# A change to a kernel

A Trainium2 kernel in raw Bass for eight cores. Each change is traced through the code before it is run; then its result is given, and at the end why.

## The inputs

From the reference program:

~~~python
kernel_name = 'mk_seq_preln_d1_jaxref_1024_73b811'
def setup_inputs(seed: int = 0):
    np.random.seed(seed)
    _w = jnp.asarray
    def _L0_attn_setup():
        import jax, jax.numpy as jnp
        import numpy as np
        B, S, D = (2, 2048, 1024)
        H, DH = (16, 64)
        WINDOW = 128
        key = jax.random.key(seed)
        k1, k2, k3 = jax.random.split(key, 3)
        x = jax.random.normal(k1, (B, S, D), dtype=jnp.float32)
        w_qkv = jax.random.normal(k2, (D, 3 * D), dtype=jnp.float32) * (1.0 / np.sqrt(D))
        w_out = jax.random.normal(k3, (D, D), dtype=jnp.float32) * (1.0 / np.sqrt(D))
        return {'x': x, 'w_qkv': w_qkv, 'w_out': w_out}
    _L0_attn_in = _L0_attn_setup()
    def _L0_ffn_setup():
        import jax, jax.numpy as jnp
        import numpy as np
        QB = 127.0
        EPS = 1e-05
        def _ste(x, q):
            return x + jax.lax.stop_gradient(q - x)
        def bitlinear(x, W, b):
            w_scale = jnp.clip(jnp.mean(jnp.abs(W)), EPS, None)
            Wq = _ste(W, jnp.clip(jnp.round(W / w_scale), -1.0, 1.0) * w_scale)
            x_scale = jnp.clip(jnp.max(jnp.abs(x), axis=-1, keepdims=True), EPS, None)
            xq = _ste(x, jnp.clip(jnp.round(x * (QB / x_scale)), -QB - 1.0, QB) * (x_scale / QB))
            return jnp.einsum('bnd,hd->bnh', xq, Wq) + b
        key = jax.random.key(seed)
        k0, k1, k2 = jax.random.split(key, 3)
        B, N, D = (8, 4096, 1024)
        H = int(D * 4.0)
        x = jax.random.normal(k0, (B, N, D), dtype=jnp.float32)
        W1 = jax.random.normal(k1, (H, D), dtype=jnp.float32) * 0.02
        b1 = jnp.zeros((H,), dtype=jnp.float32)
        W2 = jax.random.normal(k2, (D, H), dtype=jnp.float32) * 0.02
        b2 = jnp.zeros((D,), dtype=jnp.float32)
        return {'x': x, 'W1': W1, 'b1': b1, 'W2': W2, 'b2': b2}
    _L0_ffn_in = _L0_ffn_setup()
    _d = {
        "L0_attn_x": _L0_attn_in["x"],
        "L0_attn_w_qkv": _L0_attn_in["w_qkv"],
        "L0_attn_w_out": _L0_attn_in["w_out"],
        "L0_ffn_W1": _L0_ffn_in["W1"],
        "L0_ffn_b1": _L0_ffn_in["b1"],
        "L0_ffn_W2": _L0_ffn_in["W2"],
        "L0_ffn_b2": _L0_ffn_in["b2"],
    }
    _x0 = _d["L0_attn_x"]
    _d["L0_attn_x"] = jax.random.normal(jax.random.fold_in(jax.random.key(seed), 1), (16, 2048, 1024), dtype=_x0.dtype)
    del _x0
    return _d
~~~

## The kernel

This version passes the check below. Parts that the changes do not touch are left out, as marked.

~~~python
import numpy as np
import ml_dtypes
from contextlib import ExitStack
import concourse.bass as bass
import concourse.mybir as mybir
from concourse.bass_utils import run_bass_kernel_spmd
F32 = mybir.dt.float32
BF16 = mybir.dt.bfloat16
F16 = mybir.dt.float16
F8 = mybir.dt.float8e4
AF = mybir.ActivationFunctionType
ALU = mybir.AluOpType
AX = mybir.AxisListType
B, S, D = 16, 2048, 1024
NCORES = 8
SEQ_PC = B // NCORES
T = 128
TPS = S // T
DC = D // 128
HN, DH = 16, 64
HF = 4096
NEG = -1.0e9
RND = 1536.0
RNW = 192.0
BIG = 3.0e38
_SB_BASE = 16640
_SB_TOP = 229376
# ... lines 28 to 33 left out
def _build(nt):
    ntok = nt * T
    nstep = 4 * nt
    nc = bass.Bass("TRN2", target_bir_lowering=False)
    x_d = nc.dram_tensor("xc", [ntok, D], F32, kind="ExternalInput").ap()
    wqkv_d = nc.dram_tensor("wqkv", [D, 3 * D], F32, kind="ExternalInput").ap()
    wout_d = nc.dram_tensor("wout", [D, D], F32, kind="ExternalInput").ap()
    w1_d = nc.dram_tensor("w1t", [D, HF], F32, kind="ExternalInput").ap()
    w2_d = nc.dram_tensor("w2t", [HF, D], F32, kind="ExternalInput").ap()
    b1_d = nc.dram_tensor("b1", [HF], F32, kind="ExternalInput").ap()
    b2_d = nc.dram_tensor("b2", [D], F32, kind="ExternalInput").ap()
    identb_d = nc.dram_tensor("identb", [128, 128], BF16, kind="ExternalInput").ap()
    masks_d = nc.dram_tensor("masks", [128, 384], F32, kind="ExternalInput").ap()
    y_d = nc.dram_tensor("y", [ntok, D], F32, kind="ExternalOutput").ap()
    x1_d = nc.dram_tensor("x1sp", [ntok, D], F32, kind="Internal").ap()
# ... lines 49 to 56 left out
    identb = sb("identb", 128, BF16)
    masks = sb("masks", 384, F32)
# ... lines 59 to 68 left out
    fhc = [sb("fhc0", 8, F32), sb("fhc1", 8, F32)]
# ... lines 70 to 76 left out
    wqkv = sb("wqkv_sb", DC * 3 * D, BF16)
# ... lines 78 to 82 left out
    xlnT = [sb("xlnT%d" % i, D, BF16) for i in range(2)]
# ... lines 84 to 88 left out
    PT = [sb("PT%d" % i, D, BF16) for i in range(2)]
    attn = sb("attn", D, BF16)
    attnT = sb("attnT", D, BF16)
    stg = [sb("stg%d" % i, D, F32) for i in range(2)]
# ... lines 93 to 103 left out
    hb = [sb("hb%d" % i, 512, F32) for i in range(4)]
    assert cur[0] <= A1, cur[0]
    cur[0] = A1
    hq = sb("hq", HF, F16)
    hqT = sb("hqT", HF, BF16)
    assert cur[0] <= A2
    x1r = [xr[2], xr[3], xr[4], xr[0]]
    xcb = stg[0:2]
    xq = xln.bitcast(F16)
    xqT = xlnT[0]
    yb = msc
    b1q = sb("b1q", D, F32, at=tern_at)
    xqb = xln
    hqb = hq.bitcast(BF16)
    with ExitStack() as ctx:
        def ps(name, n, dt):
            return ctx.enter_context(nc.psum_tensor(name, [128, n], dt)).ap()
        sc = [ps("sc0", 512, F32), ps("sc1", 512, F32)]
        av = ps("av", 1024, F32)
        fb = [ps("f0", 512, F32), ps("f1", 512, F32)]
        tb = [ps("tA", 1024, BF16), ps("tB", 1024, BF16)]
        tbf = [tb[0].bitcast(F32), tb[1].bitcast(F32)]
        SEMS = []
        def sem(name):
            s = _Sem(name)
            s.h = ctx.enter_context(nc.semaphore(name))
            SEMS.append(s)
            return s
        ESEM = {"pe": sem("sP"), "dve": sem("sV"), "act": sem("sA"),
                "pool": sem("sG")}
        d_const = sem("dC")
        d_bias = [sem("dB%d" % i) for i in range(5)]
        d_xlnT = [sem("dU%d" % i) for i in range(2)]
        d_at = sem("dA")
        d_wst = [sem("dW%d" % i) for i in range(16)]
        d_x = [sem("dX%d" % i) for i in range(5)]
        d_stg = [sem("dS%d" % i) for i in range(6)]
        d_sp = [sem("dP%d" % i) for i in range(5)]
        d_x1 = [sem("dL%d" % i) for i in range(4)]
        d_y = [sem("dY%d" % i) for i in range(2)]
        d_xt = sem("dT")
        d_tq = [sem("dQ%d" % i) for i in range(4)]
        QUEUE = {"pe": [], "dve": [], "act": [], "pool": [], "sp": []}
        def op(q, fn, waits=(), sig=True):
            s = ESEM[q] if sig else None
            QUEUE[q].append(([w for w in waits if w is not None], fn, s, 1))
            if s is None:
                return None
            s.n += 1
            return (s, s.n)
        def dma(q, out, in_, s, waits=()):
            QUEUE[q].append((
                [w for w in waits if w is not None],
                lambda e: e.dma_start(out=out, in_=in_), s, 16))
            s.n += 16
            return (s, s.n)
        def dma_tr(out, in_, s, waits=()):
            o = out.rearrange("p (c k) -> p c k", c=8)
            QUEUE["sp"].append((
                [w for w in waits if w is not None],
                lambda e: e.dma_start_transpose(out=o, in_=in_), s, 16))
            s.n += 16
            return (s, s.n)
        def mm(out, lhsT, rhs, start, stop, waits=(), sig=False):
            return op("pe", lambda e: e.matmul(out=out, lhsT=lhsT, rhs=rhs,
                                               start=start, stop=stop),
                      waits, sig)
        def tr(out, in_, ident, waits=(), sig=False):
            return op("pe", lambda e: e.transpose(out=out, in_=in_,
                                                  identity=ident), waits, sig)
        def act(out, in_, func, waits=(), bias=None, scale=None, accum=None):
            kw = {}
            if bias is not None:
                kw["bias"] = bias
            if scale is not None:
                kw["scale"] = scale
            if accum is not None:
                kw["accum_out"] = accum
            return op("act", lambda e: e.activation(out=out, in_=in_, func=func,
                                                    **kw), waits)
        def ts(q, out, in0, s1, s2, op0, op1=None, waits=()):
            if op1 is None:
                return op(q, lambda e: e.tensor_scalar(
# ... lines 187 to 190 left out
        def tt(q, out, in0, in1, o, waits=()):
            return op(q, lambda e: e.tensor_tensor(out=out, in0=in0, in1=in1,
                                                   op=o), waits)
        def stt(out, in0, s, in1, op0, op1, waits=(), accum=None):
            if accum is None:
                return op("dve", lambda e: e.scalar_tensor_tensor(
                    out=out, in0=in0, scalar=s, in1=in1, op0=op0, op1=op1),
                    waits)
            return op("dve", lambda e: e.scalar_tensor_tensor(
                out=out, in0=in0, scalar=s, in1=in1, op0=op0, op1=op1,
                accum_out=accum), waits)
# ... lines 202 to 205 left out
        def recip(out, in_, waits=()):
            return op("dve", lambda e: e.reciprocal(out=out, in_=in_), waits)
        def vcopy(out, in_, waits=()):
            return op("dve", lambda e: e.tensor_copy(out=out, in_=in_), waits)
        def memset(q, ap_, val, waits=()):
            return op(q, lambda e: e.memset(ap_, val), waits)
        tk = {}
        def tok(*key):
            return tk.get(key if len(key) > 1 else key[0])
        tfree = [None, None]
        tturn = [0]
        def tbank():
            i = tturn[0]
            tturn[0] = 1 - i
            return i
        k1 = memset("pool", c_eps, 1e-5)
        k1 = memset("pool", c_rnd, RND)
        tk["konst"] = k1
        def load_x(t):
            s = t % 5
            tk["x", t] = dma("sp", xr[s], x_d[t * T:(t + 1) * T, :], d_x[s],
                             [tok("spill", t - 5), tok("sq", t - 5)])
# ... lines 228 to 240 left out
        npc = len(pieces)
        piece_ld = {}
        def piece_load(i):
            src, dst, key = pieces[i]
            piece_ld[i] = dma("sp", wst[i % 16], src, d_wst[i % 16],
                              [tok("cast", i - 16)])
        def piece_cast(i):
            src, dst, key = pieces[i]
            w = [piece_ld[i]]
            if i % 2 == 0:
                v = vcopy(dst, wst[i % 16], w)
                tk[key + ("v",)] = v
            else:
                v = act(dst, wst[i % 16], AF.Copy, w)
                tk[key + ("a",)] = v
            tk["cast", i] = v
        for i in range(8):
            piece_load(i)
            if i == 3:
                load_x(1)
        def ln1_stats(t):
            x = xr[t % 5]
            c = lnc[t % 2]
            a = None
            for h in range(2):
                a = op("dve", lambda e, o=c[:, 6 * h:6 * h + 6],
                       i=x[:, h * 512:(h + 1) * 512]: e.bn_stats(out=o, in_=i),
                       [tok("x", t), tok("xln", t - 2), tok("ln", t - 2)])
            tk["mv", t] = op("dve", lambda e: e.bn_aggr(
                out=c[:, 12:14], in_=c[:, 0:12]), [a])
        def ln1_rstd(t):
            c = lnc[t % 2]
            b = act(c[:, 14:15], c[:, 13:14], AF.Ln,
                    [tok("mv", t), tok("konst")], bias=c_eps)
            tk["ln", t] = act(c[:, 15:16], c[:, 14:15], AF.Exp, [b],
                              scale=-0.5)
        def ln1_nmr(t):
            c = lnc[t % 2]
            tk["nmr", t] = op("dve", lambda e: e.scalar_tensor_tensor(
                out=c[:, 16:17], in0=c[:, 12:13], scalar=-1.0,
                in1=c[:, 15:16], op0=ALU.mult, op1=ALU.mult), [tok("ln", t)])
        def xln_(t):
            c = lnc[t % 2]
            tk["xln", t] = ts("pool", xln, xr[t % 5], c[:, 15:16], c[:, 16:17],
                              ALU.mult, ALU.add,
                              [tok("nmr", t), tok("ln", t), tok("x", t),
                               tok("xlnT", t - 1)])
        def x_pe(t):
            b = tbank()
            for c in range(DC):
                tk["X", t] = tr(tb[b][:, c * 128:(c + 1) * 128],
                                xln[:, c * 128:(c + 1) * 128], identb,
                                [tok("xln", t), tfree[b], tok("cb")]
                                if c == 0 else (), sig=(c == DC - 1))
            tk["xlnT", t] = tfree[b] = act(xlnT[t % 2], tb[b], AF.Copy,
                                           [tok("X", t)])
        def x_tr(t):
            tk["xlnT", t] = dma_tr(xlnT[t % 2], xln, d_xlnT[t % 2],
                                   [tok("xln", t), tok("V", t - 2, 1)])
        ffree = [None, None]
        def qk_pe(t, g, half):
            p = None
            w = [tok("xlnT", t), ffree[half], tok("w", g, "v"),
                 tok("w", g, "a")]
            for pr in range(4):
                col = g * D + (half * 4 + pr) * 128
                for c in range(DC):
                    p = mm(fb[half][:, pr * 128:(pr + 1) * 128],
                           wqkv[:, c * 3 * D + col:c * 3 * D + col + 128],
                           xlnT[t % 2][:, c * 128:(c + 1) * 128],
                           c == 0, c == DC - 1, w, sig=(pr == 3 and c == 7))
                    w = ()
            tk["QK"[g], t, half] = p
        def qk_ev(t, g, half):
            if g == 0:
                dst = qT[t % 2][:, half * 512:(half + 1) * 512]
            else:
                o = (t % 3) * D + half * 512
                dst = kT[:, o:o + 512]
            ffree[half] = act(dst, fb[half], AF.Copy,
                              [tok("QK"[g], t, half),
                               tok("S", 4 * (t - 2) + 3)])
            tk["qT" if g == 0 else "kT", t, half] = ffree[half]
        def v_pe(t, half):
            w = [tok("xlnT", t), ffree[half], tok("w", 2, "v"),
                 tok("w", 2, "a")]
            p = None
            for c in range(DC):
                o = c * 3 * D + 2 * D + half * 512
                p = mm(fb[half], xlnT[t % 2][:, c * 128:(c + 1) * 128],
                       wqkv[:, o:o + 512], c == 0, c == DC - 1,
                       w if c == 0 else (), sig=(c == DC - 1))
            tk["V", t, half] = p
        def v_ev(t, half):
            ffree[half] = act(vh[t % 3][:, half * 512:(half + 1) * 512],
                              fb[half], AF.Copy,
                              [tok("V", t, half), tok("AV", 4 * (t - 2) + 3)])
            tk["vh", t, half] = ffree[half]
        kT4 = kT.rearrange("p (s r k) -> p s r k", s=3, r=8)
        def keys_of(t, pr, lo):
            if t % TPS == 0:
                return kT4[lo:lo + 64, t % 3, pr, :]
            s = t % 3
            if s == 0:
                return kT4[lo:lo + 64, 0:3:2, pr, :]
            return kT4[lo:lo + 64, s - 1:s + 1, pr, :]
        def s_pe(j):
            t, c = j // 4, j % 4
            n = 128 if t % TPS == 0 else 256
            w = [tok("qT", t, c // 2), tok("kT", t, c // 2), tok("TTR", j - 1)]
            p = None
            for pp in range(2):
                pr = 2 * c + pp
                for o in range(2):
                    p = mm(sc[o][:, pp * 256:pp * 256 + n],
                           qT[t % 2][64 * o:64 * o + 64,
                                     pr * 128:(pr + 1) * 128],
                           keys_of(t, pr, 64 * o), True, True, w,
                           sig=(pp == 1 and o == 1))
                    w = ()
            tk["S", j] = p
        def ttr(j):
            t, c = j // 4, j % 4
            first = t % TPS == 0
            n = 128 if first else 256
            if first:
                m = masks[:, 128:256]
            elif t % 3 == 0:
                m = masks[:, 128:384]
            else:
                m = masks[:, 0:256]
            v = None
            w = [tok("S", j), tok("cm"), tok("EXP", j - 2), tok("EXP", 4 * (t - 2) + 3)]
            for pp in range(2):
                for o in range(2):
                    hh = pp * 2 + o
                    col = 4 * c + hh
                    v = op("dve", lambda e, i=sc[o][:, pp * 256:pp * 256 + n],
                           u=msc[j % 2][:, hh * 256:hh * 256 + n],
                           a=cells[t % 2][:, col:col + 1]:
                           e.tensor_tensor_reduce(
                               out=u, in0=i, in1=m, scale=-0.125, scalar=BIG,
                               op0=ALU.add, op1=ALU.min, accum_out=a), w)
                    tk["ttr", j, hh] = v
                    w = ()
            tk["TTR", j] = v
        def ex(j, hh):
            t, c = j // 4, j % 4
            n = 128 if t % TPS == 0 else 256
            col = 4 * c + hh
            cl = cells[t % 2]
            v = act(probs[j % 2][:, hh * 256:hh * 256 + n],
                    msc[j % 2][:, hh * 256:hh * 256 + n], AF.Exp,
                    [tok("ttr", j, hh), tok("T", j - 2), tok("rcp", t - 2, 1)],
                    bias=cl[:, col:col + 1], scale=-1.0,
                    accum=cl[:, 16 + col:17 + col])
            if hh == 3:
                tk["EXP", j] = v
# ... lines 399 to 445 left out
        def norm(t, half):
            cl = cells[t % 2]
            a = recip(cl[:, 32 + 8 * half:40 + 8 * half],
                      cl[:, 16 + 8 * half:24 + 8 * half],
                      [tok("EXP", 4 * t + 2 * half + 1)])
            tk["rcp", t, half] = a
            r = cl[:, 32 + 8 * half:40 + 8 * half]
            tk["N", t, half] = tt(
                "dve",
                attn[:, half * 512:(half + 1) * 512].rearrange(
                    "p (h d) -> p h d", h=8),
                av[:, half * 512:(half + 1) * 512].rearrange(
                    "p (h d) -> p h d", h=8),
                r.unsqueeze(2).to_broadcast([128, 8, 64]), ALU.mult,
                [a, tok("AV", 4 * t + 2 * half + 1), tok("attnT", t - 1)])
        def at_tr(t):
            tk["attnT", t] = dma_tr(attnT, attn, d_at,
                                    [tok("N", t, 0), tok("N", t, 1),
                                     tok("O", t - 1, 1)])
        def o_pe(t, half, dst, free):
            w = [tok("attnT", t), free, tok("w", 3, "v"), tok("w", 3, "a")]
            p = None
            for c in range(DC):
                o = c * D + half * 512
                p = mm(dst, attnT[:, c * 128:(c + 1) * 128], wout[:, o:o + 512],
                       c == 0, c == DC - 1, w if c == 0 else (),
                       sig=(c == DC - 1))
            tk["O", t, half] = p
# ... lines 474 to 480 left out
        def ln2_sum(t):
# ... lines 482 to 484 left out
            tk["nmean", t] = ts("dve", nmean[:, t:t + 1],
                                rsum[:, 2 * t:2 * t + 1], -1.0 / D, None,
                                ALU.mult, waits=[a])
        def ln2_sq(t):
            tk["sq", t] = act(junk, xr[t % 5], AF.Square,
                              [tok("R", t, 0), tok("R", t, 1),
                               tok("nmean", t), tok("sq", t - 1)],
                              bias=nmean[:, t:t + 1],
                              accum=ssq[:, t:t + 1])
        def spill(t):
            tk["spill", t] = dma("pool", x1_d[t * T:(t + 1) * T, :], xr[t % 5],
                                 d_sp[t % 5],
                                 [tok("R", t, 0), tok("R", t, 1)])
# ... lines 498 to 512 left out
        task_ld = {}
        def task_src(kind, i):
            if kind in ("a1", "q1"):
                return w1_d[(i // 4) * 128:(i // 4 + 1) * 128,
                            (i % 4) * D:(i % 4 + 1) * D]
            return w2_d[i * 128:(i + 1) * 128, :]
        def slot(n):
            return n % 6 if n < 96 else n % 2
        last_user = {}
        prior = {}
        for n in range(ntask):
            prior[n] = last_user.get(slot(n))
            last_user[slot(n)] = n
        def task_load(n):
            kind, i = tasks[n]
            k = slot(n)
            task_ld[n] = dma("sp", stg[k], task_src(kind, i), d_stg[k],
                             [tok("task", prior[n]), tok("w", 3, "a"),
                              tok("w", 3, "v")])
        def scale_sum(g):
            tk["wsum", g] = red(wsc[:, 10 + g:11 + g],
                                absc[:, 32 * g:32 * g + 32],
                                ALU.add, [tok("absa", g), tok("absv", g)])
        def scale_pe(g):
            b = tbank()
            p = mm(tbf[b][:, 0:1], ones, wsc[:, 10 + g:11 + g], True, True,
                   [tok("wsum", g), tfree[b], tok("ones")], sig=True)
# ... lines 540 to 544 left out
            tk["thr", g] = ts("dve", wsc[:, o + 3:o + 4], wsc[:, o:o + 1],
                              1.0 / 127.0, None, ALU.mult, waits=[a])
        def task_pool(n):
            kind, i = tasks[n]
# ... lines 549 to 553 left out
        def task_run(n):
            kind, i = tasks[n]
            s = stg[slot(n)]
            g = 0 if kind[1] == "1" else 1
            if kind[0] == "a":
                a = absc[:, 32 * g + i:32 * g + i + 1]
                if i % 2 == 0:
                    v = red(a, s, ALU.add, [task_ld[n]], absv=True)
                    tk["absv", g] = v
                else:
                    v = act(s, s, AF.Abs, [task_ld[n]], accum=a)
                    tk["absa", g] = v
                tk["task", n] = v
            else:
                if g == 0:
                    o = (i // 4) * HF + (i % 4) * D
                    dst = W1q[:, o:o + D]
                else:
                    dst = W2q[:, i * D:(i + 1) * D]
                w = tern[i % 2]
                v = ts("dve", w, w, RNW + 1.0, RNW - 1.0, ALU.min, ALU.max,
                       [tok("task", n)])
                v = op("dve", lambda e: e.tensor_scalar(
                    out=dst, in0=w, scalar1=-RNW, scalar2=None, op0=ALU.add,
                    saturate=False),
                    [v, tok("w", 3, "a"), tok("w", 3, "v")]
                    + [tok("task", k) for k in range(90, 96) if g == 1])
                tk["ternq", i % 2] = v
                tk["wq", g] = v
# ... lines 583 to 589 left out
        def load_bias(i):
# ... lines 591 to 597 left out
            tk["b1", i] = dma("sp", b1s[i],
                              b1_d[i * D:(i + 1) * D].partition_broadcast(128),
                              d_bias[i], w)
        def front_pool(t, waits=()):
            tk["xc", t] = ts("pool", xcb[t % 2], x1r[t % 4], 1.0,
                             nmean[:, t:t + 1], ALU.mult, ALU.add,
                             waits=[tok("x1", t), tok("nmean", t),
                                    tok("xq", t - 2)] + list(waits))
        def add_bias(t):
            x = x1r[t % 4]
            tk["xbias", t] = tt("pool", x, x, b2b, ALU.add,
                                [tok("b2"), tok("xc", t)])
        def front_max(t):
            c = fqc[t % 2]
            a = red(c[:, 0:1], xcb[t % 2], ALU.max,
                    [tok("xc", t), tok("hb", t - 2, 7)], absv=True)
            a = ts("dve", c[:, 1:2], c[:, 0:1], rstd2[:, t:t + 1], 1e-5,
                   ALU.mult, ALU.max, [a, tok("rstd2", t)])
            r = recip(c[:, 2:3], c[:, 1:2], [a])
            r = ts("dve", c[:, 3:4], c[:, 2:3], rstd2[:, t:t + 1], 127.0,
                   ALU.mult, ALU.mult, [r])
            tk["sq1", t] = r
            tk["dq", t] = ts("dve", c[:, 4:5], c[:, 1:2], wsc[:, 3:4], None,
                             ALU.mult, waits=[a, tok("thr", 0)])
        def front_q(t):
            c = fqc[t % 2]
            a = ts("dve", xq, xcb[t % 2], c[:, 3:4], RND,
                   ALU.mult, ALU.add,
                   [tok("sq1", t), tok("xqT", t - 1) if t else tok("xlnT", nt - 1)])
            tk["xq", t] = ts("dve", xqb, xq, -RND, None, ALU.add, waits=[a])
        def xt(t):
            tk["xqT", t] = dma_tr(xqT, xqb, d_xt,
                                  [tok("xq", t), tok("W1", t - 1, 7),
                                   tok("V", nt - 2, 1)])
        ub = [sc[0], sc[1], fb[0], fb[1]]
        ufree = [None] * 4
        def ubank(t, u):
            return (2, 3, 2, 3, 2, 3, 0, 1)[u] if t == 0 else u % 4
        def w1_pe(t, u):
            b = ubank(t, u)
            w = [tok("xqT", t), ufree[b], tok("wq", 0)]
            p = None
            for c in range(DC):
                o = c * HF + u * 512
                p = mm(ub[b], xqT[:, c * 128:(c + 1) * 128],
                       W1q[:, o:o + 512], c == 0, c == DC - 1,
                       w if c == 0 else (), sig=(c == DC - 1))
            tk["W1", t, u] = p
        def pre_gelu(t, u):
            c = fqc[t % 2]
            b = ubank(t, u)
            tk["hb", t, u] = ufree[b] = stt(
                hb[u % 4], ub[b], c[:, 4:5], b1s[u // 2][:, (u % 2) * 512:(u % 2 + 1) * 512],
                ALU.mult, ALU.add,
                [tok("W1", t, u), tok("dq", t), tok("b1", u // 2),
                 tok("V", nt - 1, 1),
                 tok("gelu", t, u - 4) if u >= 4 else tok("gelu", t - 1, u + 4)])
        def gelu(t, u):
            tk["gelu", t, u] = act(
                hbuf[:, u * 512:(u + 1) * 512], hb[u % 4], AF.Gelu,
                [tok("hb", t, u), tok("V", nt - 1, 1), tok("hmax", t - 1, u // 2),
                 tok("rnd", t - 1, u // 2)])
        def hmax(t, r):
            tk["hmax", t, r] = red(
                fhc[t % 2][:, r:r + 1], hbuf[:, r * 1024:(r + 1) * 1024],
                ALU.max, [tok("gelu", t, 2 * r + 1), tok("out", t - 2)],
                absv=True)
        def fh(t):
# ... lines 666 to 669 left out
            tk["fh", t] = ts("dve", c[:, 6:7], c[:, 5:6], 127.0, None,
                             ALU.mult, waits=[r])
            tk["s2", t] = ts("dve", c[:, 7:8], c[:, 4:5], wsc[:, 8:9], None,
                             ALU.mult, waits=[a, tok("thr", 1)])
        def rnd(t, r):
            tk["rnd", t, r] = act(
                hq[:, r * 1024:(r + 1) * 1024],
                hbuf[:, r * 1024:(r + 1) * 1024], AF.Identity,
                [tok("fh", t), tok("hqT", t - 1, r), tok("O", nt - 1, 1)],
                bias=c_rnd, scale=fhc[t % 2][:, 6:7])
        def unoff(t, r):
            tk["hq", t, r] = ts("dve", hqb[:, r * 1024:(r + 1) * 1024],
                                hq[:, r * 1024:(r + 1) * 1024], -RND, None,
                                ALU.add, waits=[tok("rnd", t, r)])
        def tq(t, r):
            tk["hqT", t, r] = dma_tr(hqT[:, r * 1024:(r + 1) * 1024],
                                     hqb[:, r * 1024:(r + 1) * 1024], d_tq[r],
                                     [tok("hq", t, r), tok("W2", t - 1)])
        def w2_pe(t, k0, k1):
            p = None
            for k in range(k0, k1):
                w = []
                if k == 0:
                    w = [tok("out", t - 1), tok("wq", 1)]
                if k % 8 == 0:
                    w = w + [tok("hqT", t, k // 8)]
                for n in range(2):
                    p = mm(av[:, n * 512:(n + 1) * 512],
                           hqT[:, k * 128:(k + 1) * 128],
                           W2q[:, k * D + n * 512:k * D + (n + 1) * 512],
                           k == 0, k == 31, w, sig=(k == 31 and n == 1))
                    w = ()
            if k1 == 32:
                tk["W2", t] = p
        def out(t):
            tk["out", t] = stt(yb[t % 2], av, fhc[t % 2][:, 7:8], x1r[t % 4],
                               ALU.mult, ALU.add,
                               [tok("W2", t), tok("s2", t), tok("xbias", t),
                                tok("y", t - 2), tok("EXP", nstep - 1)])
            tk["y", t] = dma("sp", y_d[t * T:(t + 1) * T, :], yb[t % 2],
                             d_y[t % 2], [tok("out", t)])
        ln1_stats(0)
        ln1_rstd(0)
        ln1_nmr(0)
        xln_(0)
        x_pe(0)
        for i in range(8, 12):
            piece_load(i)
        dma("sp", masks, masks_d, d_const, [tk["cb"]])
        tk["cm"] = (d_const, d_const.n)
        for i in range(8):
            piece_cast(i)
        ln1_stats(1)
        ln1_rstd(1)
        ln1_nmr(1)
        xln_(1)
        x_pe(1)
        for i in range(12, 24):
            piece_load(i)
            if i == 15:
                load_x(2)
        load_x(3)
        for i in range(8, 16):
            piece_cast(i)
        for g in range(2):
            for h in range(2):
                qk_pe(0, g, h)
                qk_ev(0, g, h)
        for i in range(24, npc):
            piece_load(i)
        for i in range(16, 24):
            piece_cast(i)
        s_pe(0)
        ttr(0)
        for h in range(2):
            v_pe(0, h)
            v_ev(0, h)
        for hh in range(4):
            ex(0, hh)
        load_x(4)
        at_step = [[] for _ in range(nstep)]
        n = 0
        for j in range(4, nstep):
            k = 1
            if j < 40 and j % 3 == 0:
                k = 2
            elif 40 <= j < 80 and j % 8 == 5:
                k = 2
            for _ in range(k):
                if n < ntask:
                    at_step[j].append(n)
                    n += 1
        assert n == ntask
        assert max(j for j in range(nstep) if at_step[j]) <= nstep - 10
        step_of = {n: j for j in range(nstep) for n in at_step[j]}
        sum_step = {step_of[31] + 1: 0, step_of[91] + 1: 1}
        to_load = list(range(ntask))
        def fill(t, c, h):
            last = t + 1 == nt
            if c == 2 and t >= 1:
                def res():
                    ffree[h] = resid(t - 1, h, fb[h])
                return (lambda: o_pe(t - 1, h, fb[h], ffree[h])), res
            if c == 2:
                return None, None
            if not last:
                if c < 2:
                    return ((lambda: qk_pe(t + 1, c, h)),
                            (lambda: qk_ev(t + 1, c, h)))
                return (lambda: v_pe(t + 1, h)), (lambda: v_ev(t + 1, h))
            u = {0: 0, 1: 2, 3: 4}[c] + h
            def mms():
                ufree[2 + h] = ffree[h]
                w1_pe(0, u)
            def ev():
# ... lines 785 to 789 left out
        for j in range(nstep):
            t, c = j // 4, j % 4
            f1, e1 = fill(t, c, 0)
            f2, e2 = fill(t, c, 1)
            nxt = j + 1 < nstep
            mine = at_step[j]
            late = t == nt - 1
            if j == 3:
                tk["ones"] = memset("pool", ones, 1.0,
                                    [tok("w", 3, "a"), tok("w", 3, "v")])
            while j >= 2 and to_load and (prior[to_load[0]] is None or
                               tok("task", prior[to_load[0]]) is not None):
                task_load(to_load.pop(0))
            for n in at_step[j + 1] if nxt else ():
                if tasks[n][0][0] == "q":
                    task_pool(n)
            if c == 1 and 2 <= t and t + 3 < nt:
                load_x(t + 3)
            if nxt:
                s_pe(j + 1)
                ttr(j + 1)
            if prev_ev is not None:
                prev_ev()
            if c == 3 and t >= 1:
                ln2_sum(t - 1)
                spill(t - 1)
            if nxt:
                ex(j + 1, 0)
                ex(j + 1, 1)
            if c == 0 and t >= 2:
                ln2_sq(t - 2)
            if c == 2 and t + 2 < nt:
                ln1_rstd(t + 2)
            if f1 is not None:
                f1()
                e1() if c != 2 and not late else None
            for n in mine:
                if tasks[n][0][0] == "a":
                    task_run(n)
            if c == 1:
                for n in mine:
                    if tasks[n][0][0] == "q":
# ... lines 832 to 835 left out
            if j >= 1:
                av_pe(j - 1)
            if c == 0 and t >= 1:
                norm(t - 1, 1)
                at_tr(t - 1)
            if c == 2 and f1 is not None:
                e1()
            if c == 2:
                norm(t, 0)
                if t + 2 < nt:
                    ln1_nmr(t + 2)
                    xln_(t + 2)
                    x_tr(t + 2)
            t_pe(j)
            pt_ev(j, on_act=((c == 2 and any(tasks[n][0][0] == "q"
                                             for n in mine))
                             or (late and c < 2)))
            if late and c != 2:
                e1()
            if f2 is not None:
                f2()
            prev_ev = e2
            if c != 1:
                for n in mine:
                    if tasks[n][0][0] == "q":
                        task_run(n)
            if c == 1 and t + 2 < nt:
                ln1_stats(t + 2)
            if j in sum_step:
                scale_sum(sum_step[j])
            if j - 1 in sum_step:
                scale_pe(sum_step[j - 1])
            if j < 2:
                for i in range(24 + 4 * j, 28 + 4 * j):
                    piece_cast(i)
            if t == nt - 3 and c == 3:
                load_x1(0)
                load_bias(0)
            if t == nt - 2:
                if c == 0:
                    ln2_rstd(0, nt - 4)
                    front_pool(0, [tok("task", n) for n in
                                   range(ntask - 2, ntask)])
                if c == 1:
# ... lines 880 to 888 left out
            if late:
                if c == 1:
                    load_x1(2)
                if c == 2:
                    for u in range(4):
                        gelu(0, u)
                if c == 3:
                    front_max(1)
                    front_q(1)
        ufree[0] = ufree[1] = tok("TTR", nstep - 1)
        lt = nt - 1
        av_pe(nstep - 1)
        for u in (4, 5):
            pre_gelu(0, u)
        norm(lt, 1)
        at_tr(lt)
        for u in (6, 7):
            w1_pe(0, u)
            pre_gelu(0, u)
        xt(1)
        hmax(0, 0)
        hmax(0, 1)
        for u in range(4, 8):
            gelu(0, u)
        hmax(0, 2)
        hmax(0, 3)
        fh(0)
        for h in range(2):
            o_pe(lt, h, av[:, h * 512:(h + 1) * 512], tok("N", lt, 1))
        for r in range(4):
            rnd(0, r)
        for u in range(4):
            w1_pe(1, u)
            pre_gelu(1, u)
# ... lines 923 to 927 left out
        for h in range(2):
            resid(lt, h, av[:, h * 512:(h + 1) * 512])
        ln2_sum(lt)
        for t in (lt - 1, lt):
            ln2_sq(t)
        spill(lt)
        tk["out", -1] = tok("R", lt, 1)
        add_bias(0)
        add_bias(1)
        front_pool(2)
        add_bias(2)
        for it in range(nt):
            if it >= 1:
                for r in range(4):
                    tq(it, r)
                out(it - 1)
            if it + 3 < nt:
                load_x1(it + 3)
            if it + 1 < nt:
                for u in range(8):
# ... lines 948 to 951 left out
                    if u % 2 == 1 and u >= 3:
                        hmax(it + 1, u // 2 - 1)
                hmax(it + 1, 3)
                fh(it + 1)
                for r in range(4):
                    rnd(it + 1, r)
                    unoff(it + 1, r)
            if it == 1:
                ln2_rstd(nt - 4, nt)
            if it == 0:
                front_max(2)
                front_q(2)
            if it + 2 < nt:
                xt(it + 2)
                if it + 3 < nt:
                    front_pool(it + 3)
                    add_bias(it + 3)
                    front_max(it + 3)
                    front_q(it + 3)
            w2_pe(it, 0, 32)
        out(nt - 1)
        QUEUE["sp"].append(([tok("y", nt - 2), tok("y", nt - 1)], None, None, 0))
        def run(q):
            def body(eng):
                seen = {}
                for waits, fn, s, amt in QUEUE[q]:
                    for ws, val in waits:
                        if val > 0 and seen.get(ws.name, 0) < val:
                            eng.wait_ge(ws.h, val)
                            seen[ws.name] = val
                    if fn is None:
                        continue
                    ins = fn(eng)
                    if s is not None:
                        ins.then_inc(s.h, amt)
# ... lines 987 to 996 left out
    identb = np.eye(128, dtype=ml_dtypes.bfloat16)
# ... lines 998 to 1001 left out
    masks = np.concatenate([m_prev, m_cur, m_prev], axis=1)
    return identb, np.ascontiguousarray(masks)
_NC_CACHE = {}
# ... lines 1005 to 1007 left out
    wqkv = np.ascontiguousarray(np.asarray(L0_attn_w_qkv, dtype=np.float32))
# ... lines 1009 to 1013 left out
    identb, masks = _consts()
    nt = SEQ_PC * TPS
    if nt not in _NC_CACHE:
# ... lines 1017 to 1031 left out
~~~

## The check

Each version is built for the chip and then run in the instruction-level simulator with its race detector on. The run must end, and the outputs must be finite and agree with the reference within bounds. A version can fail by a data race, a semaphore race, a deadlock, NaN or inf, wrong values, a read of memory that it has not written, or a refusal by the build. The simulator fills memory that was never written with NaN and refuses most reads of bytes that still belong to an earlier tile.

## Change 1, to the kernel above

~~~diff
--- before.py
+++ after.py
@@ -110,7 +110,7 @@
     x1r = [xr[2], xr[3], xr[4], xr[0]]
     xcb = stg[0:2]
     xq = xln.bitcast(F16)
-    xqT = xlnT[0]
+    xqT = xlnT
     yb = msc
     b1q = sb("b1q", D, F32, at=tern_at)
     xqb = xln
@@ -141,7 +141,7 @@
         d_sp = [sem("dP%d" % i) for i in range(5)]
         d_x1 = [sem("dL%d" % i) for i in range(4)]
         d_y = [sem("dY%d" % i) for i in range(2)]
-        d_xt = sem("dT")
+        d_xt = [sem("dT%d" % i) for i in range(2)]
         d_tq = [sem("dQ%d" % i) for i in range(4)]
         QUEUE = {"pe": [], "dve": [], "act": [], "pool": [], "sp": []}
         def op(q, fn, waits=(), sig=True):
@@ -258,6 +258,10 @@
             piece_load(i)
             if i == 3:
                 load_x(1)
+        dma("sp", masks, masks_d, d_const, [tk["cb"]])
+        tk["cm"] = (d_const, d_const.n)
+        for i in range(8, 16):
+            piece_load(i)
         def ln1_stats(t):
             x = xr[t % 5]
             c = lnc[t % 2]
@@ -293,7 +297,7 @@
                                 [tok("xln", t), tfree[b], tok("cb")]
                                 if c == 0 else (), sig=(c == DC - 1))
             tk["xlnT", t] = tfree[b] = act(xlnT[t % 2], tb[b], AF.Copy,
-                                           [tok("X", t)])
+                                           [tok("X", t), tok("V", t - 2, 1)])
         def x_tr(t):
             tk["xlnT", t] = dma_tr(xlnT[t % 2], xln, d_xlnT[t % 2],
                                    [tok("xln", t), tok("V", t - 2, 1)])
@@ -331,6 +335,16 @@
                        wqkv[:, o:o + 512], c == 0, c == DC - 1,
                        w if c == 0 else (), sig=(c == DC - 1))
             tk["V", t, half] = p
+        def v_pe_first(t):
+            w = [tok("xlnT", t), ffree[0], ffree[1]]
+            for c in range(DC):
+                for half in range(2):
+                    o = c * 3 * D + 2 * D + half * 512
+                    tk["V", t, half] = mm(
+                        fb[half], xlnT[t % 2][:, c * 128:(c + 1) * 128],
+                        wqkv[:, o:o + 512], c == 0, c == DC - 1,
+                        w + [tok("cast", 16 + c)], sig=(c == DC - 1))
+                    w = []
         def v_ev(t, half):
             ffree[half] = act(vh[t % 3][:, half * 512:(half + 1) * 512],
                               fb[half], AF.Copy,
@@ -458,6 +472,16 @@
                     "p (h d) -> p h d", h=8),
                 r.unsqueeze(2).to_broadcast([128, 8, 64]), ALU.mult,
                 [a, tok("AV", 4 * t + 2 * half + 1), tok("attnT", t - 1)])
+        def at_pe(t):
+            b = tbank()
+            for c in range(DC):
+                tk["AT", t] = tr(tb[b][:, c * 128:(c + 1) * 128],
+                                 attn[:, c * 128:(c + 1) * 128], identb,
+                                 [tok("N", t, 0), tok("N", t, 1), tfree[b]]
+                                 if c == 0 else (), sig=(c == DC - 1))
+            tk["attnT", t] = tfree[b] = act(attnT, tb[b], AF.Copy,
+                                            [tok("AT", t),
+                                             tok("O", t - 1, 1)])
         def at_tr(t):
             tk["attnT", t] = dma_tr(attnT, attn, d_at,
                                     [tok("N", t, 0), tok("N", t, 1),
@@ -526,7 +550,7 @@
         def task_load(n):
             kind, i = tasks[n]
             k = slot(n)
-            task_ld[n] = dma("sp", stg[k], task_src(kind, i), d_stg[k],
+            task_ld[n] = dma("pool", stg[k], task_src(kind, i), d_stg[k],
                              [tok("task", prior[n]), tok("w", 3, "a"),
                               tok("w", 3, "v")])
         def scale_sum(g):
@@ -626,9 +650,9 @@
                    [tok("sq1", t), tok("xqT", t - 1) if t else tok("xlnT", nt - 1)])
             tk["xq", t] = ts("dve", xqb, xq, -RND, None, ALU.add, waits=[a])
         def xt(t):
-            tk["xqT", t] = dma_tr(xqT, xqb, d_xt,
-                                  [tok("xq", t), tok("W1", t - 1, 7),
-                                   tok("V", nt - 2, 1)])
+            w = tok("W1", t - 2, 7) if t >= 2 else tok("V", nt - 2 + t, 1)
+            tk["xqT", t] = dma_tr(xqT[t % 2], xqb, d_xt[t % 2],
+                                  [tok("xq", t), w])
         ub = [sc[0], sc[1], fb[0], fb[1]]
         ufree = [None] * 4
         def ubank(t, u):
@@ -639,7 +663,7 @@
             p = None
             for c in range(DC):
                 o = c * HF + u * 512
-                p = mm(ub[b], xqT[:, c * 128:(c + 1) * 128],
+                p = mm(ub[b], xqT[t % 2][:, c * 128:(c + 1) * 128],
                        W1q[:, o:o + 512], c == 0, c == DC - 1,
                        w if c == 0 else (), sig=(c == DC - 1))
             tk["W1", t, u] = p
@@ -684,76 +708,84 @@
         def tq(t, r):
             tk["hqT", t, r] = dma_tr(hqT[:, r * 1024:(r + 1) * 1024],
                                      hqb[:, r * 1024:(r + 1) * 1024], d_tq[r],
-                                     [tok("hq", t, r), tok("W2", t - 1)])
-        def w2_pe(t, k0, k1):
-            p = None
-            for k in range(k0, k1):
+                                     [tok("hq", t, r), tok("W2", t - 1, r)])
+        def w2_pe(t, halves):
+            for k in range(32):
                 w = []
                 if k == 0:
-                    w = [tok("out", t - 1), tok("wq", 1)]
+                    w = [tok("out", t - 1, 0), tok("out", t - 1, 1),
+                         tok("wq", 1)]
                 if k % 8 == 0:
                     w = w + [tok("hqT", t, k // 8)]
-                for n in range(2):
+                for n in halves:
                     p = mm(av[:, n * 512:(n + 1) * 512],
                            hqT[:, k * 128:(k + 1) * 128],
                            W2q[:, k * D + n * 512:k * D + (n + 1) * 512],
-                           k == 0, k == 31, w, sig=(k == 31 and n == 1))
+                           k == 0, k == 31, w,
+                           sig=(k % 8 == 7 and n == halves[-1]))
                     w = ()
-            if k1 == 32:
-                tk["W2", t] = p
-        def out(t):
-            tk["out", t] = stt(yb[t % 2], av, fhc[t % 2][:, 7:8], x1r[t % 4],
-                               ALU.mult, ALU.add,
-                               [tok("W2", t), tok("s2", t), tok("xbias", t),
-                                tok("y", t - 2), tok("EXP", nstep - 1)])
-            tk["y", t] = dma("sp", y_d[t * T:(t + 1) * T, :], yb[t % 2],
-                             d_y[t % 2], [tok("out", t)])
+                if k % 8 == 7:
+                    tk["W2", t, k // 8] = p
+            for n in halves:
+                tk["W2n", t, n] = p
+        def out(t, half=None):
+            lo, hi = (0, D) if half is None else (half * 512, half * 512 + 512)
+            v = stt(yb[t % 2][:, lo:hi], av[:, lo:hi], fhc[t % 2][:, 7:8],
+                    x1r[t % 4][:, lo:hi], ALU.mult, ALU.add,
+                    [tok("W2n", t, hi // 512 - 1), tok("s2", t),
+                     tok("xbias", t), tok("y", t - 2), tok("EXP", nstep - 1)])
+            tk["out", t] = tk["out", t, 0] = tk["out", t, 1] = v
+            s = d_y[t % 2] if half != 1 else d_y[1 - t % 2]
+            tk["y", t] = dma("sp", y_d[t * T:(t + 1) * T, lo:hi],
+                             yb[t % 2][:, lo:hi], s,
+                             [v, tok("y", t - 1) if half == 1 else None])
+            tk["yh", t, half] = tk["y", t]
         ln1_stats(0)
         ln1_rstd(0)
         ln1_nmr(0)
         xln_(0)
         x_pe(0)
-        for i in range(8, 12):
-            piece_load(i)
-        dma("sp", masks, masks_d, d_const, [tk["cb"]])
-        tk["cm"] = (d_const, d_const.n)
-        for i in range(8):
+        for i in range(4):
             piece_cast(i)
         ln1_stats(1)
         ln1_rstd(1)
         ln1_nmr(1)
         xln_(1)
+        for i in range(4, 8):
+            piece_cast(i)
         x_pe(1)
-        for i in range(12, 24):
+        for i in range(16, 24):
             piece_load(i)
-            if i == 15:
-                load_x(2)
+        load_x(2)
+        nxt_cast = 8
+        for t, g in ((0, 0), (1, 0), (0, 1), (1, 1)):
+            for h in range(2):
+                qk_pe(t, g, h)
+            for h in range(2):
+                for i in range(nxt_cast, nxt_cast + 2):
+                    piece_cast(i)
+                    if i + 16 < npc:
+                        piece_load(i + 16)
+                nxt_cast += 2
+                qk_ev(t, g, h)
+            if (t, g) == (0, 1):
+                s_pe(0)
+                ttr(0)
+        assert nxt_cast == 24
         load_x(3)
-        for i in range(8, 16):
-            piece_cast(i)
-        for g in range(2):
-            for h in range(2):
-                qk_pe(0, g, h)
-                qk_ev(0, g, h)
-        for i in range(24, npc):
-            piece_load(i)
-        for i in range(16, 24):
-            piece_cast(i)
-        s_pe(0)
-        ttr(0)
-        for h in range(2):
-            v_pe(0, h)
-            v_ev(0, h)
+        load_x(4)
         for hh in range(4):
             ex(0, hh)
-        load_x(4)
+        v_pe_first(0)
+        for h in range(2):
+            v_ev(0, h)
         at_step = [[] for _ in range(nstep)]
         n = 0
-        for j in range(4, nstep):
+        for j in range(7, nstep):
             k = 1
-            if j < 40 and j % 3 == 0:
+            if j < 43 and j % 3 == 0:
                 k = 2
-            elif 40 <= j < 80 and j % 8 == 5:
+            elif 43 <= j < 80 and j % 6 == 5:
                 k = 2
             for _ in range(k):
                 if n < ntask:
@@ -766,12 +798,14 @@
         to_load = list(range(ntask))
         def fill(t, c, h):
             last = t + 1 == nt
+            if t == 0:
+                if c == 0:
+                    return (lambda: v_pe(1, h)), (lambda: v_ev(1, h))
+                return None, None
             if c == 2 and t >= 1:
                 def res():
                     ffree[h] = resid(t - 1, h, fb[h])
                 return (lambda: o_pe(t - 1, h, fb[h], ffree[h])), res
-            if c == 2:
-                return None, None
             if not last:
                 if c < 2:
                     return ((lambda: qk_pe(t + 1, c, h)),
@@ -794,15 +828,15 @@
             nxt = j + 1 < nstep
             mine = at_step[j]
             late = t == nt - 1
-            if j == 3:
+            if j == 5:
                 tk["ones"] = memset("pool", ones, 1.0,
                                     [tok("w", 3, "a"), tok("w", 3, "v")])
-            while j >= 2 and to_load and (prior[to_load[0]] is None or
-                               tok("task", prior[to_load[0]]) is not None):
-                task_load(to_load.pop(0))
             for n in at_step[j + 1] if nxt else ():
                 if tasks[n][0][0] == "q":
                     task_pool(n)
+            while j >= 5 and to_load and (prior[to_load[0]] is None or
+                               tok("task", prior[to_load[0]]) is not None):
+                task_load(to_load.pop(0))
             if c == 1 and 2 <= t and t + 3 < nt:
                 load_x(t + 3)
             if nxt:
@@ -818,11 +852,14 @@
                 ex(j + 1, 1)
             if c == 0 and t >= 2:
                 ln2_sq(t - 2)
-            if c == 2 and t + 2 < nt:
+            if c == (2 if t else 1) and t + 2 < nt:
                 ln1_rstd(t + 2)
+            if j == 2:
+                x_pe(2)
             if f1 is not None:
                 f1()
-                e1() if c != 2 and not late else None
+                if c != 2 and not late:
+                    e1()
             for n in mine:
                 if tasks[n][0][0] == "a":
                     task_run(n)
@@ -842,10 +879,13 @@
                 e1()
             if c == 2:
                 norm(t, 0)
-                if t + 2 < nt:
+                if 1 <= t and t + 2 < nt:
                     ln1_nmr(t + 2)
                     xln_(t + 2)
                     x_tr(t + 2)
+            if j == 1:
+                ln1_nmr(2)
+                xln_(2)
             t_pe(j)
             pt_ev(j, on_act=((c == 2 and any(tasks[n][0][0] == "q"
                                              for n in mine))
@@ -859,14 +899,14 @@
                 for n in mine:
                     if tasks[n][0][0] == "q":
                         task_run(n)
-            if c == 1 and t + 2 < nt:
+            if c == (1 if t else 0) and t + 2 < nt:
                 ln1_stats(t + 2)
             if j in sum_step:
                 scale_sum(sum_step[j])
             if j - 1 in sum_step:
                 scale_pe(sum_step[j - 1])
-            if j < 2:
-                for i in range(24 + 4 * j, 28 + 4 * j):
+            if 1 <= j <= 4:
+                for i in range(22 + 2 * j, 24 + 2 * j):
                     piece_cast(i)
             if t == nt - 3 and c == 3:
                 load_x1(0)
@@ -892,20 +932,21 @@
                 if c == 2:
                     for u in range(4):
                         gelu(0, u)
+                    front_pool(2)
                 if c == 3:
                     front_max(1)
                     front_q(1)
+                    xt(1)
         ufree[0] = ufree[1] = tok("TTR", nstep - 1)
         lt = nt - 1
         av_pe(nstep - 1)
         for u in (4, 5):
             pre_gelu(0, u)
         norm(lt, 1)
-        at_tr(lt)
         for u in (6, 7):
             w1_pe(0, u)
             pre_gelu(0, u)
-        xt(1)
+        at_pe(lt)
         hmax(0, 0)
         hmax(0, 1)
         for u in range(4, 8):
@@ -913,6 +954,9 @@
         hmax(0, 2)
         hmax(0, 3)
         fh(0)
+        front_max(2)
+        front_q(2)
+        xt(2)
         for h in range(2):
             o_pe(lt, h, av[:, h * 512:(h + 1) * 512], tok("N", lt, 1))
         for r in range(4):
@@ -931,10 +975,10 @@
         for t in (lt - 1, lt):
             ln2_sq(t)
         spill(lt)
-        tk["out", -1] = tok("R", lt, 1)
+        tk["out", -1, 0] = tok("R", lt, 0)
+        tk["out", -1, 1] = tok("R", lt, 1)
         add_bias(0)
         add_bias(1)
-        front_pool(2)
         add_bias(2)
         for it in range(nt):
             if it >= 1:
@@ -958,19 +1002,22 @@
                     unoff(it + 1, r)
             if it == 1:
                 ln2_rstd(nt - 4, nt)
-            if it == 0:
-                front_max(2)
-                front_q(2)
-            if it + 2 < nt:
+            if it + 2 < nt and it >= 1:
                 xt(it + 2)
-                if it + 3 < nt:
-                    front_pool(it + 3)
-                    add_bias(it + 3)
-                    front_max(it + 3)
-                    front_q(it + 3)
-            w2_pe(it, 0, 32)
-        out(nt - 1)
-        QUEUE["sp"].append(([tok("y", nt - 2), tok("y", nt - 1)], None, None, 0))
+            if it + 3 < nt:
+                front_pool(it + 3)
+                add_bias(it + 3)
+                front_max(it + 3)
+                front_q(it + 3)
+            if it + 1 < nt:
+                w2_pe(it, (0, 1))
+            else:
+                w2_pe(it, (0,))
+                w2_pe(it, (1,))
+        for half in range(2):
+            out(nt - 1, half)
+        QUEUE["sp"].append(([tok("y", nt - 2), tok("yh", nt - 1, 0),
+                             tok("yh", nt - 1, 1)], None, None, 0))
         def run(q):
             def body(eng):
                 seen = {}
~~~

### Trace

**Step 1. The diff in order.**
- `xqT = xlnT`, `d_xt` a pair: the FFN transposed input now alternates over both xlnT buffers. One semaphore is added.
- Masks DMA and `piece_load(8..15)` move ahead of the prologue.
- `x_pe`: its copy gains a wait on V(t-2,1).
- New `v_pe_first`: banks f0 and f1, waiting on casts 16..23.
- New `at_pe`: PE transpose of attn through a tb bank into attnT.
- `task_load` moves to the Pool queue.
- `xt`, `w1_pe`: index t%2.
- `tq`, `w2_pe`, `out`: per-quarter W2 tokens, per-half W2n and out tokens, split last store.
- Prologue: Q and K of tiles 0 and 1, casts and loads interleaved, x loads moved.
- Task schedule starts at 7. `fill` at t=0 gives only V(1). `ones` and task loads start at j=5, and loads follow `task_pool`.
- Tile 2 goes through `x_pe`. Its stats, rstd, nmr and xln move earlier. Casts 24..31 fall at j=1..4.
- Tail: earlier `front_pool(2)`, `xt(1)`, `front_max(2)`, `front_q(2)`, `xt(2)`. `out,-1` is split in two.

**Step 2. wst slots in the prologue.** Loads 0..15 use slots 0..15 once each. Loads 16..23 are emitted after casts 0..7, so each finds its `tok("cast", i - 16)`. In the Q/K loop, cast i is followed by load i+16: cast 8 gives load 24, cast 15 gives load 31, and cast 16 would give 32, excluded by `i + 16 < npc` for 32 pieces. The loop makes 8 pairs of casts, so `nxt_cast` ends at 24 and the assert holds. Casts 24..31 follow: `22 + 2 * j` gives 24,25 at j=1 and 30,31 at j=4. Nothing is cast before its load.

**Step 3. Weights before use.** Could (0,1) find only part of the K weights cast? Casts 8..11 fall in trip (0,0) and 12..15 in (1,0), so `tok("w", 1, "v"/"a")` names casts 14 and 15 before (0,1). `v_pe_first` at c waits for cast 16+c, ACT and DVE casts alike. The piece list is left out; two other facts fit that order: 24 pieces of [128,1024] fill wqkv, and each group's eight are cast before its use. The accumulation groups in f0 and f1 are interleaved but sit in different banks. Both `ffree` tokens are on the first matmul, and each half signals at c=7.

**Step 4. wout, ones and stg.** The first `o_pe` is at j=6 (t=1, c=2). Task loads and the `ones` memset start at j=5. Casts 30 and 31 are emitted at j=4, so the `tok("w", 3, ...)` waits are the final ones. Closed.

**Step 5. xlnT[0] and tile 2.** Stats(2) are at j=0, waiting on xln(0) and ln(0). rstd, nmr and xln_(2) are at j=1, with xln_(2) waiting on xlnT(1), the ACT copy that follows the PE reads of xln. At j=2 `x_pe(2)` copies into xlnT[0] after V(0,1). Q/K(0) matmuls stand earlier in PE order, and matmuls complete in order. `x_tr(3)` at t=1 waits on V(1,1), emitted at j=0. Tile 3 stats are at t=1, c=1, before rstd at c=2.

**Step 6. fill at t=0.** V(1,0) and V(1,1) at j=0 are evacuated at j=0 and by `prev_ev` at j=1. K(1) is already in kT slot 1, needed by `s_pe(4)`. At j=1..3 `f1`, `e1`, `f2` and `e2` are None, and each use is guarded. `qk_pe(2,0,h)` at j=4 waits on `ffree` from v_ev(1,h).

**Step 7. Task schedule.** Doubles at 9,12,..,42 number 12, and those at 47,53,..,77 number 6. For 128 tasks, 110 steps are needed, 7..116; the bound is 118. Task 31 lands at step 30, sum at 31, `scale_pe` at 32. This part is the old schedule shifted by three up to task 48, so readiness of thr(0) is as before. Task 91 is at step 80, `scale_pe` at 82, and task 96 at step 85 has `task_pool` at 84, after thr(1).

Could a load now come after its `task_pool`? For n≥98 the prior is n-2, whose pool op is emitted at step(n)-3. The load follows in that same j, two before pool(n). For n<96 the prior is six back, at least four steps earlier. Could tern be overwritten before its run? The task list is left out. With q and a alternating up to 91, i and i-2 are four tasks apart, hence at least three steps. In 92..127 the rate is one, so run(i-2) at step s-2 precedes pool(i) at s-1. This holds on the visible constraints.

**Step 8. Pool DMAs.** fp32 to fp32 into SBUF is legal from that queue. The waits still carry the prior user's token, also when that is Pool's own semaphore. Each slot's semaphore has one DMA in flight, because the prior task waited for its load.

**Step 9. xqT pair.** xt(0) waits on V(30,1), the last reader of xlnT[0]. xt(1) waits on V(31,1), emitted at t=30. xt(2) waits on W1(0,7), emitted just before in the tail. xt(3) at it=1 waits on W1(1,7), emitted at it=0. The single xln/xqb is protected because `front_q(t)` waits on xqT(t-1): front_q(2) follows xt(1), front_q(3) at it=0 follows xt(2), and front_q(4) at it=1 follows xt(3).

**Step 10. Early front_pool(2), front_max(2).** x1(2) is loaded at late c=1. xcb[0] waits on xq(0), after the front_max(0) and front_q(0) reads. fqc[0] waits on hb(0,7), emitted earlier. `add_bias(2)` follows xc(2). rstd2 column 2 comes from `ln2_rstd(0, nt - 4)`.

**Step 11. at_pe.** attn is read after both N tokens. The bank waits on `tfree`. attnT is written after O(30,1), which also followed the last DMA into it. Output bf16 matches the input, as the transpose requires. ACT reads that bank only after AT. In DVE order, norm(lt,1) sits behind pre_gelu(0,4) and (0,5), which need gelu(0,0) and (0,1), emitted earlier. No cycle exists, because every wait names a token emitted earlier.

**Step 12. W2 tokens.** With halves (0,1), the signal at k=8r+7, n=1 comes after all reads of quarter r. `tq(t+1,r)` needs exactly that. out(t) has hi//512-1 = 1, the last matmul. In the last trip W2n(31,0) comes from the first pass and W2n(31,1) from the second; the halves of av are separate 2 KiB banks, so DVE reading the first beside PE writing the second is no collision.

**Step 13. Store semaphores.** Half 0 of tile 31 uses d_y[1], after y(29) through `out`. Half 1 uses d_y[0] and waits on y(30). No two increments overlap, and the final wait covers both.

**Step 14. `tk["out", -1]` is gone.** `hmax(1, r)` loses a wait on R(31,1), but fhc[1] had no earlier reader. `load_x1` is left out. For xr[0] it must already order against sq(30) and spill(30), which R(31,1) never covered.

**Step 15. Weighing.** No visible line leaves an access unordered. The riskiest new access is the tile 2 copy into xlnT[0], closed by `[tok("X", t), tok("V", t - 2, 1)]`; next is the quarter-wise hqT rewrite, closed by `tok("W2", t - 1, r)`. Residual doubt lies in the hidden task list and `load_x1`. The forecast is that the version passes.

Verdict before the run: it passes the check (chance of passing: 85 in 100).

### Result

The version passed the check. It also gave the right result on a Trainium2 chip.

## Why change 1 passed

A near version failed with a data race:

~~~text
RaceCondition: Single-core race (core 0)
WRITE(wst8_70) without proper synchronization with prior op WRITE(wst8_70) that updates dW8 to 16, but this WRITE only waited on dW8 >= 0. Both are SDMA packets (numbered per (queue, engine) ring, over the whole run, in the order their producers registered them): prior is packets on HWDGE queue of SP (qSPDynamicHW) engines 0,1,2,3,4,5,6,7,8,9,10,11,12,13,14,15 (#12 on engine 0); current is packets on HWDGE queue of SP (qSPDynamicHW) engines 0,1,2,3,4,5,6,7,8,9,10,11,12,13,14,15 (#29 on engine 0): same ring (engine 0), but no packet from #12 up to (not including) #29 carries DMB or WB, and a bi [cut]
[cut]
~~~

From that version to this one:

~~~diff
--- before.py
+++ after.py
@@ -758,8 +758,4 @@
             piece_load(i)
         load_x(2)
-        for i in range(24, npc):
-            piece_load(i)
-        load_x(3)
-        load_x(4)
         nxt_cast = 8
         for t, g in ((0, 0), (1, 0), (0, 1), (1, 1)):
@@ -769,4 +765,6 @@
                 for i in range(nxt_cast, nxt_cast + 2):
                     piece_cast(i)
+                    if i + 16 < npc:
+                        piece_load(i + 16)
                 nxt_cast += 2
                 qk_ev(t, g, h)
@@ -775,4 +773,6 @@
                 ttr(0)
         assert nxt_cast == 24
+        load_x(3)
+        load_x(4)
         for hh in range(4):
             ex(0, hh)
~~~

The easiest place to break is the reuse of the sixteen `wst` buffers in the prologue. `piece_load` takes its guard from `tok("cast", i - 16)` at the moment the load is emitted. If that cast has not been emitted yet, the token is None and `[w for w in waits if w is not None]` drops it silently.

The near version emitted `for i in range(24, npc): piece_load(i)` before the Q/K loop, when only casts 0 to 7 existed. Load 24 therefore looked up cast 8, got None and carried no wait. It wrote `wst` slot 8 again while load 8 was ordered by nothing. The message names that pair: two writes of `wst8_70`, the first taking dW8 to 16 and the second having waited only on `dW8 >= 0`, both on the SP queue. The Trainium skill's DMA page says two DMAs on one queue are not ordered; only the full completion semaphore orders them.

In this version `piece_load(i + 16)` follows `piece_cast(i)` inside the loop. Load 24 waits for cast 8, which itself waited for load 8, and the same holds up to load 31 after cast 15. Loads 16 to 23 are guarded by casts 0 to 7, all emitted before them. The rule comes from the code's token lookup and the message, and the skill page backs it.

The trace in hindsight. The forecast was right. Step 2 decided it: it paired each reload with an already emitted cast, "cast 8 gives load 24, cast 15 gives load 31", exactly the place where the near version raced. Recounted: casts 8 to 23 in 8 pairs, 18 double steps, 110 steps from 7 to 116, task 31 at step 30, task 91 at 80, task 96 at 85. Steps 3 and 7 leaned on the left-out piece and task lists, step 11 on the left-out setters of `tfree`, and step 14 on the left-out `load_x1`; the pass, with the right result on the chip, settles those doubts for this version.

To carry over. When loads into rotating buffers are moved earlier in code that looks up wait tokens at emission time, check that the operation releasing each slot is already emitted at the new place, since a missing token becomes no wait and the DMA queue gives two loads that write one slot no order of its own.
